# A change to a kernel

A Trainium2 kernel in raw Bass. Each change is traced through the code before it is run; then its result is given, and at the end why.

## The inputs

From the reference program:

~~~python
kernel_name = 'mk_decoder_preln_d1_seqx_r8_83f4bb'
~~~

The reference program's inputs, by name, type and shape:

~~~text
x: float32 [64, 64, 128]
ctx_768: float32 [64, 64, 96]
L0_attn_key: float32 [4, 256, 128]
L0_attn_value: float32 [4, 256, 128]
L0_attn_in_proj_weight: float32 [384, 128]
L0_attn_out_proj_weight: float32 [128, 128]
L0_xattn_Wq: float32 [128, 128]
L0_xattn_bq: float32 [128]
L0_xattn_Wk: float32 [96, 128]
L0_xattn_bk: float32 [128]
L0_xattn_Wv: float32 [96, 128]
L0_xattn_bv: float32 [128]
L0_xattn_W1: float32 [128, 256]
L0_xattn_b1: float32 [256]
L0_xattn_W2: float32 [256, 128]
L0_xattn_b2: float32 [128]
L0_ffn_wq: float32 [128, 128]
L0_ffn_wk: float32 [128, 128]
L0_ffn_wv: float32 [128, 128]
L0_ffn_wo: float32 [128, 128]
L0_ffn_w_router: float32 [128, 8]
L0_ffn_wg: float32 [8, 128, 384]
L0_ffn_wu: float32 [8, 128, 384]
L0_ffn_wd: float32 [8, 384, 128]
L0_ffn_g1: float32 [128]
L0_ffn_g2: float32 [128]
~~~

## The kernel

This version passes the check below. Parts that the changes do not touch are left out, as marked.

~~~python
from contextlib import ExitStack
import numpy as np
import concourse.bass as bass
from concourse import mybir
F32 = mybir.dt.float32
BF16 = mybir.dt.bfloat16
I32 = mybir.dt.int32
ALU = mybir.AluOpType
ACT = mybir.ActivationFunctionType
AX = mybir.AxisListType
P = 128
BATCH, SEQ, E, CE = 64, 64, 128, 96
HEADS, D = 16, 8
TOKENS = BATCH * SEQ
TILE, SUB = 512, 4
TILES = TOKENS // TILE
SUBS = TOKENS // P
EXPERTS, HIDDEN = 8, 384
HC = HIDDEN // P
FF = 256
W_GATE, W_UP, W_DOWN = 0, HIDDEN, 2 * HIDDEN
W_ALL = W_DOWN + HC * E
USED = (2 * TOKENS + EXPERTS * (P - 1)) // P
BLOCKS = USED + 1
UNROLL = 8
DUMMIES = USED - 2 * TOKENS // P
REGION = 2 * TOKENS // P
REGION_BITS = 6
assert REGION == 1 << REGION_BITS and REGION > TOKENS // P
TILES_A = 5
FULL = (2 * TILES_A * TILE - EXPERTS * (P - 1) + P - 1) // P
COVERED = (2 * TILES_A * TILE + EXPERTS * (P - 1)) // P
SEGMENTS = 2 * EXPERTS
ROW = E + 2
HELD = 4
SCALE = float(D) ** -0.5
VW = HEADS * (D + 1)
HALF = HEADS // 2
SLOTS = 4
GROUPS = HEADS // SLOTS
ROWS = P // GROUPS
QUARTER = P // 4
BANKS = 4
C_ID, C_ROT, C_LOW, C_COS, C_SIN, C_MASK, C_IOTA, C_BLK = 0, 128, 256, 384, 448, 512, 576, 584
C_ROW = C_BLK + BLOCKS
C_PAD = C_ROW + 2 * SUBS
C_NEXT = C_PAD + EXPERTS + DUMMIES
C_ALL = C_NEXT + SEGMENTS
N_FIRST_LOADS, N_LOADS = 3, 18
MOVED = 2 * SUB * 16
SCALED_FROM = 10
def slot_row(c):
    h, d = divmod(c, D)
    return h // SLOTS * ROWS + d * SLOTS + h % SLOTS
def by_slot(w):
    return w.rearrange("p (g k d) -> p g d k", g=GROUPS, d=D)
def in_slots(w):
    return w.rearrange("p (g d k) -> p g d k", g=GROUPS, d=D)
def constants():
    c = np.zeros((P, C_ALL), np.float32)
    c[:, C_ID:C_ID + P] = np.eye(P)
    half = D // 2
    for o in range(P):
        d = o % D
        if d < half:
            c[slot_row(o + half), C_ROT + slot_row(o)] = -1.0
        else:
            c[slot_row(o - half), C_ROT + slot_row(o)] = 1.0
    c[:, C_LOW:C_LOW + P] = np.triu(np.ones((P, P)), 1)
    inv = 1.0 / 10000.0 ** (np.arange(0, D, 2, dtype=np.float32) / D)
    freqs = np.einsum("i,j->ij", np.arange(SEQ, dtype=np.float32), inv)
    emb = np.concatenate([freqs, freqs], axis=-1)
    c[:, C_COS:C_COS + SEQ] = np.tile(np.repeat(np.cos(emb).T, SLOTS, axis=0), (GROUPS, 1))
    c[:, C_SIN:C_SIN + SEQ] = np.tile(np.repeat(np.sin(emb).T, SLOTS, axis=0), (GROUPS, 1))
    q, k = np.arange(P)[:, None] % SEQ, np.arange(SEQ)[None, :]
    c[:, C_MASK:C_MASK + SEQ] = np.where(k > q, -1e30, 0.0)
    c[:, C_IOTA:C_IOTA + EXPERTS] = np.arange(EXPERTS)
    c[:, C_BLK:C_BLK + BLOCKS] = np.arange(BLOCKS)
    p, sub = np.arange(P)[:, None], np.arange(SUBS)[None, :]
    for k in range(2):
        c[:, C_ROW + k * SUBS:C_ROW + (k + 1) * SUBS] = k * TOKENS + p * SUBS + sub
    c[:, C_NEXT:C_NEXT + SEGMENTS] = REGION
    c[:, C_NEXT + EXPERTS - 1] = REGION - EXPERTS * REGION
    c[:, C_PAD:C_PAD + EXPERTS + DUMMIES] = 2 * TOKENS + P * np.arange(EXPERTS + DUMMIES)[None, :] + p
    return c
SELF, CROSS, ROTARY = range(3)
KINDS = 3
JOBS = sorted(((t, k) for t in range(TILES) for k in range(KINDS)), key=lambda x: 3 * x[0] + 10 * x[1])
N_JOBS = len(JOBS)
TILE_OF, KIND_OF = [t for t, _ in JOBS], [k for _, k in JOBS]
JOB_OF = {x: n for n, x in enumerate(JOBS)}
DISTANCE = 4
assert all(JOB_OF[t, k + 1] - JOB_OF[t, k] >= DISTANCE for t in range(TILES) for k in range(KINDS - 1))
STEPS = {
    2: {SELF: (((), ("st",)), ((), ("ap",)), ((), ("xT",)), (("k",), ())),
        CROSS: (((), ("st",)), ((), ("ap", "cT")), ((), ("k",)), ((), ("xT",))),
        ROTARY: (((), ("st",)), ((), ("ap",)), ((), ("xT",)), (("k",), ("kr", "ap3")))},
    1: {SELF: ((("q",), ("v",)), ((), ()), ((), ()), ((), ())),
        CROSS: ((("q",), ("v",)), ((), ()), ((), ()), ((), ())),
        ROTARY: ((("q",), ("qr",)), ((), ("v",)), ((), ()), ((), ()))},
    -1: {SELF: (((), ()), (("oT",), ("wo",)), ((), ()), ((), ())),
         CROSS: (((), ()), (("oT",), ("h0",)), (("h1",), ()), (("ff",), ())),
         ROTARY: (((), ()), (("oT",), ("wo", "st2")), ((), ("ap2",)), ((), ("hT",)))},
    -2: {SELF: (((), ()), ((), ()), ((), ()), ((), ())),
         CROSS: (((), ()), ((), ()), ((), ()), ((), ())),
         ROTARY: (((), ("lg",)), (("c0",), ("c1", "c2")), ((), ("rk",)), (("pl",), ("s0",)))},
    -3: {SELF: (((), ()), ((), ()), ((), ()), ((), ())),
         CROSS: (((), ()), ((), ()), ((), ()), ((), ())),
         ROTARY: ((("s1",), ("s2",)), (("s3",), ()), ((), ()), ((), ()))},
}
MOVES = ("s0", "s1", "s2", "s3")
CHOICE = ("c0", "c1", "c2")
TABLES_A, TABLES_B = ("ta0", "ta1", "ta2"), ("tb0", "tb1", "tb2", "tb3", "tb4")
NOT_ON_PE = ("st", "ap", "ap3", "st2", "ap2", "pl") + CHOICE + MOVES + TABLES_A + TABLES_B
def steps_at(n, p, place):
    for away in (-3, -2, -1, 1, 2):
        if 0 <= n + away < N_JOBS and not (away == -2 and n == N_JOBS - 1 and p > 0):
            for name in STEPS[away][KIND_OF[n + away]][p][place]:
                yield name, n + away
    if n == N_JOBS - 1 and place == 1 and p < len(TABLES_A):
        yield TABLES_A[p], n
def first_steps():
    for name in ("st", "ap", "xT", "k", "q", "v"):
        yield name, 0
    for name in ("st", "ap", "xT", "k"):
        yield name, 1
LAST = N_JOBS - 1
TAIL = (
    (("oT", LAST),),
    (("c0", LAST - 2), ("wo", LAST)),
    (("c1", LAST - 2), ("st2", LAST)),
    (("c2", LAST - 2),),
    (("rk", LAST - 2),),
    (("pl", LAST - 2), ("lg", LAST - 1)),
    (("s0", LAST - 2), ("c0", LAST - 1)),
    (("s1", LAST - 2), ("c1", LAST - 1)),
    (("s2", LAST - 2), ("c2", LAST - 1)),
    (("s3", LAST - 2), ("rk", LAST - 1)),
    (("ap2", LAST), ("pl", LAST - 1)),
    (("s0", LAST - 1), ("hT", LAST)),
    (("s1", LAST - 1), ("lg", LAST)),
    (("s2", LAST - 1), ("c0", LAST)),
    (("s3", LAST - 1), ("c1", LAST)),
    (("c2", LAST),),
    (("rk", LAST),),
    (("pl", LAST),),
    (("s0", LAST), ("tb0", LAST)),
    (("s1", LAST), ("tb1", LAST)),
    (("s2", LAST), ("tb2", LAST)),
    (("s3", LAST), ("tb3", LAST)),
    (("tb4", LAST),),
)
def tail_steps(j):
    return TAIL[j + 1] if j + 1 < len(TAIL) else ()
def walk(steps, scores, shift, attend, exps):
    for n in range(N_JOBS):
        for p in range(SUB):
            following = (n, p + 1) if p < SUB - 1 else (n + 1, 0)
            if following[0] < N_JOBS:
                scores(*following)
                shift(*following)
            steps(steps_at(n, p, 0))
            if p > 0:
                attend(n, p - 1)
            elif n > 0:
                attend(n - 1, SUB - 1)
            exps(n, p)
            steps(steps_at(n, p, 1))
    attend(N_JOBS - 1, SUB - 1)
X_BANK, TAIL_BANK, Y_BANKS = 0, 1, (2, 3)
class Use:
    def __init__(self, c, bank, turn):
        self.c, self.bank, self.turn = c, bank, turn
    def filled(self):
        return self.c + 1
    def drained(self):
        return self.turn + 1
def count_uses():
    uses, norms = {}, {}
    turns = [0] * BANKS
    def new(key, bank=None):
        bank = len(uses) % BANKS if bank is None else bank
        uses[key] = Use(len(uses), bank, turns[bank])
        turns[bank] += 1
    def steps(items, bank=None):
        for name, n in items:
            if name in ("st", "st2"):
                norms[name, n] = len(norms) + 1
            if name not in NOT_ON_PE:
                new((name, n), bank)
    def exps(n, p):
        for g in range(2):
            new(("tr", n, p, g))
    steps(first_steps())
    walk(steps, lambda n, p: None, lambda n, p: None, lambda n, p: new(("att", n, p)), exps)
    held = list(turns)
    for j in range(-1, len(TAIL) - 1):
        steps(tail_steps(j), TAIL_BANK)
    return uses, norms, held
USES, NORMS, TURNS = count_uses()
THIRDS = {m: 0 for m in range(-1, len(NORMS) + 1)}
for (name, n), m in NORMS.items():
    if name == "st" and KIND_OF[n] == ROTARY:
        THIRDS[m] = TILE_OF[n] + 1
def wait(eng, sem, value):
    if value > 0:
        eng.wait_ge(sem, value)
def build(nc, a, out):
    with ExitStack() as ctx:
        _build(nc, ctx, a, out)
def _build(nc, ctx, a, out):
    def sb(name, shape, dt=F32):
        return ctx.enter_context(nc.sbuf_tensor(name, shape, dt))
    def sem(name):
        return ctx.enter_context(nc.semaphore(name))
    const = sb("const", [P, C_ALL])
    ident = const[:, C_ID:C_ID + P]
    identb = sb("identb", [P, P], BF16)
    maskb = sb("maskb", [P, SEQ], BF16)
    w_given = sb("w_given", [P, 4, P])
    w_given_f = sb("w_given_f", [P, 2, P])
    w_turned = sb("w_turned", [P, 2, P])
    w_a = sb("w_a", [P, 4, P])
    w_x = sb("w_x", [P, 3, P])
    w1 = sb("w1", [P, FF])
    w2 = sb("w2", [P, 2, P])
    w_f = sb("w_f", [P, 6, P])
    w_r = sb("w_r", [P, EXPERTS])
    cols = sb("cols", [P, 8])
    bias_qk = sb("bias_qk", [P, 2])
    w_xqk = sb("w_xqk", [P, 2, P])
    ident_slots = sb("ident_slots", [P, P])
    b2 = sb("b2", [P, E])
    w_exp = sb("w_exp", [P, EXPERTS, W_ALL])
    small = sb("small", [P, 16])
    fres = [sb(f"fres{r}", [P, SUB, E]) for r in range(4)]
    cin = [sb(f"cin{r}", [P, SUB, CE]) for r in range(2)]
    xh = sb("xh", [P, SUB, E])
    moved = [sb(f"moved{r}", [P, 2, SUB, ROW]) for r in range(2)]
    hn = [moved[r][:, 0, :, 0:E] for r in range(2)]
    hres = sb("hres", [P, SUB, E])
    stats = sb("stats", [P, SUB, 6])
    mv = [sb(f"mv{r}", [P, SUB, 2]) for r in range(2)]
    rstd = [sb(f"rstd{r}", [P, SUB]) for r in range(2)]
    rboth = [sb(f"rboth{r}", [P, SUB]) for r in range(2)]
    shift = [sb(f"shift{r}", [P, 2, SUB]) for r in range(2)]
    pt = sb("pt", [P, 4, SUB])
    xT = sb("xT", [P, TILE])
    cT = sb("cT", [CE, TILE])
    oT = sb("oT", [P, TILE])
    h1T = sb("h1T", [P, 2, TILE])
    hT = sb("hT", [P, TILE])
    qT = [sb(f"qT{r}", [P, TILE]) for r in range(2)]
    kS = [sb(f"kS{r}", [P, TILE]) for r in range(2)]
    room = [sb(f"room{r}", [P, HEADS * TILE]) for r in range(2)]
    xs = [room[0][:, HALF * TILE + t * TILE:HALF * TILE + (t + 1) * TILE].rearrange("p (s e) -> p s e", s=SUB)
          for t in range(TILES)]
    rope = room[1][:, HALF * TILE:(HALF + 4) * TILE].rearrange("p (k t) -> p k t", k=4)
    kbd = [room[r][:, 0:SLOTS * TILE].rearrange("p (h t) -> p h t", h=SLOTS) for r in range(2)]
    vbd = [sb(f"vbd{r}", [P, 2 * SUB * VW]) for r in range(2)]
    shifted = [sb(f"shifted{r}", [P, HEADS, SEQ]) for r in range(2)]
    probsT = [sb(f"probsT{r}", [P, HEADS // 2, P]) for r in range(2)]
    rmax = [sb(f"rmax{r}", [P, HEADS]) for r in range(2)]
    rden = [sb(f"rden{r}", [P, HEADS]) for r in range(2)]
    att = [sb(f"att{r}", [P, SUB, E]) for r in range(2)]
    ones = sb("ones", [P, P])
    warm = sb("warm", [P, 1])
    logits = sb("logits", [P, SUB, EXPERTS])
    top = sb("top", [P, SUB, EXPERTS])
    other = sb("other", [P, 2, SUB, EXPERTS])
    keyed = sb("keyed", [P, 2, SUB, EXPERTS])
    first_at = sb("first_at", [P, 2, SUB])
    chosen = sb("chosen", [P, 2, SUB, EXPERTS])
    sel = sb("sel", [P, SUB, EXPERTS])
    carried = sb("carried", [P, SUB + 1, EXPERTS])
    at_expert = sb("at_expert", [P, 2, SUB, EXPERTS])
    pos_f = sb("pos_f", [P, 2, SUB])
    pos_i = [sb(f"pos_i{r}", [P, 2, SUB], I32) for r in range(2)]
    gap, w1st, wsum = [sb(name, [P, SUB]) for name in ("gap", "w1st", "wsum")]
    region_at = sb("region_at", [P, EXPERTS])
    rank = sb("rank", [P, SUB + 1, EXPERTS])
    pad_at = sb("pad_at", [1, EXPERTS], I32)
    counts_i = sb("counts_i", [1, EXPERTS], I32)
    blocks_i = sb("blocks_i", [1, EXPERTS], I32)
    floors = sb("floors", [1, EXPERTS])
    marks = sb("marks", [1, 3, EXPERTS])
    marks_all = marks[:].rearrange("o k e -> o (k e)")
    done_a, covered, total = [marks[:, k, :] for k in range(3)]
    ended = sb("ended", [1, EXPERTS])
    jump = sb("jump", [1, SEGMENTS])
    ends = [sb(f"ends{k}", [1, SEGMENTS]) for k in range(2)]
    expert_at = sb("expert_at", [1, BLOCKS], I32)
# ... lines 293 to 298 left out
    def spare_pair(at, n):
        return [spare[:, at + r * n:at + (r + 1) * n] for r in range(2)]
    xb_at = SLOTS * TILE
    held_at = [xb_at + UNROLL * ROW, 6 * SLOTS * TILE // 2, 6 * SLOTS * TILE // 2 + W_DOWN, UNROLL * P]
# ... lines 303 to 312 left out
    moved_dram = nc.dram_tensor("moved_dram", [(EXPERTS * REGION + DUMMIES) * P, ROW], F32).ap()
    y_dram = nc.dram_tensor("y_dram", [2 * TOKENS + (EXPERTS + DUMMIES) * P, E], F32).ap()
    banks = ctx.enter_context(nc.psum_tensor("ps_s", [P, GROUPS, 512], F32))
    ps_s = banks[:, :, 0:SLOTS * SEQ].rearrange("p g (k s) -> p g k s", k=SLOTS)
    ring = [ctx.enter_context(nc.psum_tensor(f"ring{r}", [P, 512], F32)) for r in range(BANKS)]
# ... lines 318 to 366 left out
    PARTS = 8
# ... lines 368 to 371 left out
    def used(*key):
        return USES[key]
    chain = [0]
    def in_turn(dve, ins):
        chain[0] += 1
        ins.then_inc(dve_chain, 1)
        dve.wait_ge(dve_chain, chain[0])
    numbers = const[:, C_IOTA:C_IOTA + EXPERTS].unsqueeze(1).broadcast_to([P, SUB, EXPERTS])
    def per_expert(x):
        return x.unsqueeze(2).broadcast_to([P, SUB, EXPERTS])
    def choose_dve(dve, n):
        V, t, u = nc.vector, TILE_OF[n], used("lg", n)
        dve.wait_ge(ring_drained[u.bank], u.drained())
        for s in range(SUB):
# ... lines 386 to 395 left out
    def hot_dve(dve, n):
        V = nc.vector
        in_turn(dve, V.tensor_reduce(first_at[:, 0], keyed[:, 0], AX.X, ALU.min))
        in_turn(dve, V.tensor_tensor(chosen[:, 0], numbers, per_expert(first_at[:, 0]), ALU.is_equal))
        in_turn(dve, V.scalar_tensor_tensor(keyed[:, 1], chosen[:, 0], float(EXPERTS), keyed[:, 1], ALU.mult, ALU.add))
        in_turn(dve, V.tensor_reduce(first_at[:, 1], keyed[:, 1], AX.X, ALU.min))
        in_turn(dve, V.tensor_tensor(chosen[:, 1], numbers, per_expert(first_at[:, 1]), ALU.is_equal))
    def carry_dve(dve, n):
        V, t = nc.vector, TILE_OF[n]
        V.tensor_copy(carried[:, 0, :], region_at[:] if t == 0 else carried[:, SUB, :])
        in_turn(dve, V.tensor_tensor(sel[:], chosen[:, 0], chosen[:, 1], ALU.add))
        for s in range(SUB):
            add = V.tensor_tensor(carried[:, s + 1, :], carried[:, s, :], sel[:, s, :], ALU.add)
            if s < SUB - 1:
                in_turn(dve, add)
            else:
                add.then_inc(sel_ready, 1)
    def place_dve(dve, n):
        V, t, u = nc.vector, TILE_OF[n], used("rk", n)
        dve.wait_ge(ring_drained[u.bank], u.drained())
        in_turn(dve, V.tensor_tensor(at_expert[:], chosen[:], rank[:, 0:SUB, :].unsqueeze(1)
# ... lines 417 to 427 left out
    def row_blocks(dve, out, add):
        V = nc.vector
        in_turn(dve, V.tensor_scalar(counts_i[:], rank[0:1, SUB, :], float(add), None, ALU.add))
        in_turn(dve, V.tensor_scalar(blocks_i[:], counts_i[:], 7, None, ALU.logical_shift_right))
        in_turn(dve, V.tensor_copy(out, blocks_i[:]))
        first = const[0:1, C_IOTA:C_IOTA + EXPERTS]
        in_turn(dve, V.scalar_tensor_tensor(out, first, -float(REGION), out, ALU.mult, ALU.add))
    def sums(dve, src, n):
        V, k, b = nc.vector, 1, 0
        while k < n:
            V.tensor_copy(ends[b][:, 0:k], src[:, 0:k])
            in_turn(dve, V.tensor_tensor(ends[b][:, k:n], src[:, k:n], src[:, 0:n - k], ALU.add))
            src, b, k = ends[b], 1 - b, 2 * k
        return src[:, 0:n]
    def passed(dve, at, jumps, j):
        V, n = nc.vector, jumps.shape[1]
        block = const[0:1, C_BLK:C_BLK + j]
        sides = [past[:, k, 0:j * n].rearrange("o (j n) -> o j n", n=n) for k in range(2)]
        def wide(x):
            return x.unsqueeze(1).broadcast_to([1, j, n])
        in_turn(dve, V.tensor_tensor(sides[0], block.unsqueeze(2).broadcast_to([1, j, n]), wide(at), ALU.is_ge))
        in_turn(dve, V.tensor_tensor(sides[1], sides[0], wide(jumps), ALU.mult))
        in_turn(dve, V.reduce_sum(past_sum[:, 0, 0:j], sides[1], AX.X))
        in_turn(dve, V.tensor_tensor(past_sum[:, 1, 0:j], past_sum[:, 0, 0:j], block, ALU.add))
    def table_out(dve, lo, hi):
        V, n = nc.vector, hi - lo
        V.tensor_scalar(base_at[:, lo:hi], past_sum[:, 1, 0:n], float(P), None, ALU.mult)
        in_turn(dve, V.tensor_copy(expert_i[:, 0, 0:n], past_sum[:, 1, 0:n]))
        in_turn(dve, V.tensor_scalar(expert_i[:, 1, 0:n], expert_i[:, 0, 0:n], REGION_BITS, None,
                                     ALU.logical_shift_right))
        V.tensor_scalar(expert_at[:, lo:hi], expert_i[:, 1, 0:n], float(EXPERTS - 1), float(W_ALL),
                        ALU.min, ALU.mult).then_inc(experts_known, 1)
    def table_a_dve(dve, name):
        V = nc.vector
        if name == "ta0":
            row_blocks(dve, floors[:], 0)
            V.tensor_scalar(jump[:, 0:EXPERTS], floors[:], -1.0, float(REGION), ALU.mult, ALU.add)
            sums(dve, floors, EXPERTS)
        elif name == "ta1":
            passed(dve, ends[0][:, 0:EXPERTS], jump[:, 0:EXPERTS], FULL)
            table_out(dve, 0, FULL)
        else:
            in_turn(dve, V.tensor_scalar(ended[:], ends[0][:, 0:EXPERTS], float(FULL), None, ALU.min))
            V.tensor_copy(done_a[:, 0:1], ended[:, 0:1])
            V.tensor_tensor(done_a[:, 1:], ended[:, 1:], ended[:, 0:EXPERTS - 1], ALU.subtract)
            row_blocks(dve, covered, P - 1)
    def table_b_dve(dve, name):
        V, n = nc.vector, USED - FULL
        if name == "tb0":
            V.tensor_copy(pad_at[:], rank[0:1, SUB, :]).then_inc(pads_known, 1)
            row_blocks(dve, total, P - 1)
        elif name == "tb1":
            last = marks_all[:, 3 * EXPERTS - 1:3 * EXPERTS]
            in_turn(dve, V.tensor_tensor(jump[:], marks_all[:, 1:1 + SEGMENTS], marks_all[:, EXPERTS:], ALU.subtract))
            in_turn(dve, V.tensor_scalar(jump[:, SEGMENTS - 1:], last, -1.0, None, ALU.mult))
            in_turn(dve, V.tensor_tensor(jump[:], jump[:], const[0:1, C_NEXT:C_NEXT + SEGMENTS], ALU.add))
            in_turn(dve, V.tensor_tensor(past[:, 0, 0:SEGMENTS], marks_all[:, EXPERTS:], marks_all[:, 0:SEGMENTS],
                                         ALU.subtract))
        elif name == "tb2":
            sums(dve, past[:, 0, 0:SEGMENTS], SEGMENTS)
        elif name == "tb3":
            passed(dve, ends[1][:], jump[:], n)
        else:
            in_turn(dve, V.tensor_tensor(past_sum[:, 1, 0:n], past_sum[:, 1, 0:n],
                                         done_a[:, 0:1].broadcast_to([1, n]), ALU.add))
            table_out(dve, FULL, USED)
    def blocks(step):
        for j in range(USED):
            step(*divmod(j, UNROLL))
    def later(eng, sem_, value):
        if value > 0:
            eng.wait_ge(sem_, value)
    def there(i, c):
        return 0 <= i * UNROLL + c < USED
    g_bank = [banks[:, r, 0:HIDDEN] for r in range(2)]
    u_bank = [banks[:, 2 + r, 0:HIDDEN] for r in range(2)]
    x_bank = ring[X_BANK][:, 0:P]
    y_bank = [ring[b][:, 0:E] for b in Y_BANKS]
    first_load = COVERED + UNROLL - 2
    LOAD_AT = {first_load + 3 * t: t for t in range(TILES_A)}
    ADD_AT = {first_load + 3 * t + 2 + k: (t, k) for t in range(TILES_A) for k in range(2)}
    STORE_AT = {first_load + 3 * t + 5: t for t in range(TILES_A)}
    def y_at(t):
        if t < TILES_A:
            return y_pair[t % 2]
        sl = slice(t * SUB, (t + 1) * SUB)
        return [y_both[k][:, sl, :] for k in range(2)]
    def add_y(dve, t, k):
        V, y, sl = nc.vector, y_at(t), slice(t * SUB, (t + 1) * SUB)
        if k == 0:
            dve.wait_ge(base_ready, t + 1)
            dve.wait_ge(y_loaded[t], 32)
            V.tensor_tensor(y[0], y[0], residual[:, sl, :], ALU.add).then_inc(first_added, 1)
        else:
            dve.wait_ge(first_added, t + 1)
            V.tensor_tensor(residual[:, sl, :], y[0], y[1], ALU.add).then_inc(summed, 1)
    def load_y(eng, t):
        if 2 <= t < TILES_A:
            eng.wait_ge(summed, t - 1)
        for k in range(2):
            y_k = y_dram[k * TOKENS:(k + 1) * TOKENS].rearrange("(p s) e -> p s e", p=P)
            eng.dma_start(y_at(t)[k], y_k[:, t * SUB:(t + 1) * SUB, :]).then_inc(y_loaded[t], 16)
    def store_out(eng, t):
        eng.wait_ge(summed, t + 1)
        eng.dma_start(out_t[t], residual[:, t * SUB:(t + 1) * SUB, :]).then_inc(stored, 16)
    def experts_sp(sp):
        def store_pads():
            sp.wait_ge(pads_known, 1)
            for e in range(EXPERTS):
                at = sp.value_load(pad_at[0:1, e:e + 1], min_val=0, max_val=(EXPERTS * REGION - 1) * P)
                sp.dma_start(moved_dram[bass.ds(at, P), :], pads[:, e, :]).then_inc(pads_stored, 16)
        sp.wait_ge(experts_known, 1)
        for r in range(2):
            sp.wait_ge(rows_moved[r], MOVED * ((TILES_A + 1 - r) // 2))
        for j in range(USED):
            r = j % UNROLL
            if j == FULL - UNROLL:
                store_pads()
            if j == FULL:
                sp.wait_ge(experts_known, 2)
                for k in range(2):
                    sp.wait_ge(rows_moved[k], MOVED * TILES // 2)
                sp.wait_ge(pads_stored, 16 * (EXPERTS + DUMMIES))
            if j >= UNROLL:
                sp.wait_ge(y_stored[r], 16 * (j // UNROLL))
            at = sp.value_load(base_at[0:1, j:j + 1], min_val=0, max_val=(EXPERTS * REGION + DUMMIES - 1) * P)
            sp.dma_start(xb[r], moved_dram[bass.ds(at, P), :]).then_inc(xb_loaded[r], 16)
        for r in range(UNROLL):
            sp.wait_ge(y_stored[r], 16 * ((USED - r + UNROLL - 1) // UNROLL))
        for t in range(TILES_A, TILES):
            load_y(sp, t)
        for t in range(TILES):
            if t not in [STORE_AT[j] for j in STORE_AT if j < USED]:
                store_out(sp, t)
        sp.wait_ge(stored, 16 * TILES)
    def experts_pool(pool, steps):
        G = nc.gpsimd
        steps(tail_steps(-1))
        for j in range(USED):
            r = j % UNROLL
            pool.wait_ge(y_copied, j + 1)
            G.indirect_dma_start(out=y_dram, in_=yb[r], in_offset=None,
                                 out_offset=bass.IndirectOffsetOnAxis(ap=xb[r].bitcast(I32)[:, E:E + 1], axis=0))\
             .then_inc(y_stored[r], 16)
            steps(tail_steps(j))
    def experts_pe(pe, steps):
        mm = nc.tensor.matmul
        pe.wait_ge(experts_known, 1)
        pe.wait_ge(experts_loaded, 16 * (2 + HC))
        def expert(i, c):
            j = i * UNROLL + c
            at = expert_at[0:1, j:j + 1]
            if j == FULL:
                pe.wait_ge(experts_known, 2)
            return pe.value_load(at, min_val=0, max_val=(EXPERTS - 1) * W_ALL)
        def weights(at, column, n):
            span = (EXPERTS - 1) * W_ALL + n
            return w_exp[:].rearrange("p x c -> p (x c)")[:, column:column + span][:, bass.ds(at, n)]
        def rows_T(i, c):
            r = c % UNROLL
            pe.wait_ge(xb_loaded[r], (i + c // UNROLL) * 16 + 16)
            later(pe, xbT_copied, i * UNROLL + c)
            nc.tensor.transpose(x_bank, xb[r][:, 0:E], ident).then_inc(xbT_filled, 1)
        def gate_up(i, c):
            j, r = i * UNROLL + c, c % 2
            pe.wait_ge(xbT_copied, j + 1)
            pe.wait_ge(w_copied, j + 1)
            later(pe, h_ready, j - 1)
            for bank, column in ((g_bank, W_GATE), (u_bank, W_UP)):
                for k in range(HC):
                    w = w_held[c % HELD][:, column + k * P:column + (k + 1) * P]
                    last = mm(bank[r][:, k * P:(k + 1) * P], w, xbT[r], start=True, stop=True)
            last.then_inc(gu_filled, 1)
        def down(i, c, e):
            j, r = i * UNROLL + c, c % 2
            pe.wait_ge(h_ready, j + 1)
            later(pe, y_copied, j - 1)
            for k in range(HC):
                last = mm(y_bank[r], hh[r][:, k * P:(k + 1) * P], weights(e, W_DOWN + k * E, E),
                          start=(k == 0), stop=(k == HC - 1))
            last.then_inc(y_filled, 1)
        rows_T(0, 0)
        rows_T(0, 1)
        gate_up(0, 0)
        rows_T(0, 2)
        gate_up(0, 1)
        steps(tail_steps(-1))
        def step(i, c):
            e = expert(i, c)
            if there(i, c + 3):
                rows_T(i, c + 3)
            if there(i, c + 2):
                gate_up(i, c + 2)
            down(i, c, e)
            steps(tail_steps(i * UNROLL + c))
        blocks(step)
    def experts_act(act, steps):
        def hold_weights(i, c):
            j = i * UNROLL + c
            at = expert_at[0:1, j:j + 1]
            if j == FULL:
                act.wait_ge(experts_known, 2)
            e = act.value_load(at, min_val=0, max_val=(EXPERTS - 1) * W_ALL)
            span = (EXPERTS - 1) * W_ALL + W_DOWN
            w = w_exp[:].rearrange("p x c -> p (x c)")[:, 0:span][:, bass.ds(e, W_DOWN)]
            later(act, gu_filled, j - HELD + 1)
            nc.scalar.activation(w_held[c % HELD], w, ACT.Copy).then_inc(w_copied, 1)
        def rows_out(i, c):
            j = i * UNROLL + c
            act.wait_ge(xbT_filled, j + 1)
            later(act, gu_filled, j - 1)
            nc.scalar.activation(xbT[c % 2], x_bank, ACT.Copy).then_inc(xbT_copied, 1)
        def tanh(i, c):
            j, r = i * UNROLL + c, c % 2
            act.wait_ge(gu_filled, j + 1)
            later(act, h_ready, j - 1)
            nc.scalar.activation(th[r], g_bank[r], ACT.Tanh, scale=0.5).then_inc(tanh_ready, 1)
# ... lines 645 to 669 left out
    def experts_dve(dve, steps):
        V = nc.vector
        def gate(i, c):
            j, r = i * UNROLL + c, c % 2
            dve.wait_ge(tanh_ready, j + 1)
            V.scalar_tensor_tensor(th[r], th[r], 1.0, g_bank[r], ALU.add, ALU.mult).then_inc(gated, 1)
            later(dve, y_filled, j - 1)
            dve.wait_ge(gated, j + 1)
            V.tensor_tensor(hh[r], th[r], u_bank[r], ALU.mult).then_inc(h_ready, 1)
        def copy_y(i, c):
            r = c % UNROLL
            dve.wait_ge(y_filled, i * UNROLL + c + 1)
            later(dve, y_stored[r], (i + c // UNROLL) * 16)
            V.tensor_scalar(yb[r], y_bank[c % 2], xb[r][:, E + 1:E + 2], None, ALU.mult).then_inc(y_copied, 1)
# ... lines 684 to 686 left out
        def step(i, c):
            if there(i, c + 2):
                gate(i, c + 2)
            copy_y(i, c)
            if i * UNROLL + c in ADD_AT:
                add_y(dve, *ADD_AT[i * UNROLL + c])
            steps(tail_steps(i * UNROLL + c))
        blocks(step)
    def combine_dve(dve):
        for t in range(TILES_A, TILES):
            for k in range(2):
                add_y(dve, t, k)
# ... lines 699 to 702 left out
    def column(name, lo=0):
        return a[name][lo:lo + P].rearrange("(p o) -> p o", o=1)
    def nothing(n, p):
        pass
    @block.sync
    def _(sp):
        def load_x(t):
            sp.dma_start(xs[t], x_t[t]).then_inc(x_loaded[t], 16)
        def load_ctx(t):
            if t >= 2:
                sp.wait_ge(ring_filled, used("cT", JOB_OF[t - 2, CROSS]).filled())
            sp.dma_start(cin[t % 2][:], c_t[t]).then_inc(ctx_loaded[t % 2], 16)
        first = [(w_given[:, 0:3, :], a["L0_attn_in_proj_weight"].rearrange("(k p) e -> p k e", p=P)),
                 (const[:], a["const"]), (w_given[:, 3, :], a["L0_attn_out_proj_weight"])]
        assert len(first) == N_FIRST_LOADS
        load_x(0)
        for dst, src in first:
# ... lines 720 to 727 left out
        loads += [(cols[:, 0:1], column("L0_xattn_bq")), (cols[:, 1:2], column("L0_xattn_bk")),
# ... lines 729 to 731 left out
                  (w_r[:], a["L0_ffn_w_router"])]
        assert len(loads) == N_LOADS
        for dst, src in loads:
            sp.dma_start(dst, src).then_inc(weights_loaded, 16)
        def spread_keys(n):
            r = n % 2
            if n < 2:
                sp.wait_ge(keys_cleared[r], 2 - r)
            else:
                sp.wait_ge(scores_ready, SUB * (n - 1))
            if KIND_OF[n] == ROTARY:
                sp.wait_ge(k_rotated, TILE_OF[n] + 1)
            else:
                u = used("k", n)
                sp.wait_ge(ring_drained[u.bank], u.drained())
            for k in range(SLOTS):
                sp.dma_start(kbd[r][k:P:SLOTS, k, :], kS[r][k:P:SLOTS, :]).then_inc(kbd_loaded[r], 16)
        def store_dummies():
            sp.wait_ge(pads_ready, 1)
            for k in range(DUMMIES):
                rows = (EXPERTS * REGION + k) * P
                sp.dma_start(moved_dram[rows:rows + P, :], pads[:, EXPERTS + k, :]).then_inc(pads_stored, 16)
        def load_experts():
            sp.dma_start(w_exp[:, :, W_GATE:W_UP], a["L0_ffn_wg"].rearrange("x p h -> p x h"))\
              .then_inc(experts_loaded, 16)
            sp.dma_start(w_exp[:, :, W_UP:W_DOWN], a["L0_ffn_wu"].rearrange("x p h -> p x h"))\
              .then_inc(experts_loaded, 16)
            for k in range(HC):
                sp.dma_start(w_exp[:, :, W_DOWN + k * E:W_DOWN + (k + 1) * E],
                             a["L0_ffn_wd"][:, k * P:(k + 1) * P, :].rearrange("x p e -> p x e"))\
                  .then_inc(experts_loaded, 16)
# ... lines 763 to 780 left out
    def _(pe):
        mm = nc.tensor.matmul
        setup = banks[:, 2, :].rearrange("p (k c) -> p k c", c=P)
        def setup_first():
            pe.wait_ge(first_loaded, 16 * N_FIRST_LOADS)
            for k in range(4):
                last = nc.tensor.transpose(setup[:, k, :], w_given[:, k, :], ident)
            last.then_inc(setup_filled, 1)
            pe.wait_ge(setup_drained, 1)
# ... lines 790 to 802 left out
        def transposes(ps_g, src, rows=P):
            for s in range(SUB):
                last = nc.tensor.transpose(ps_g[0:rows, s * P:(s + 1) * P], src[:, s, :], ident)
            return last
        def values(ps_g, src, w):
            halves = w.rearrange("p (k q d) -> p q k d", q=2, d=D)
            for b in range(2 * SUB):
                for q in range(2):
                    o = ps_g[SEQ * q:SEQ * q + SEQ, b * SEQ:(b + 1) * SEQ].rearrange("p (k d) -> p k d", d=D)
                    last = mm(o, src[:, b * SEQ:(b + 1) * SEQ], halves[:, q], start=True, stop=True)
            return last
        def drained(u):
            pe.wait_ge(ring_drained[u.bank], u.drained())
        def free(u):
            wait(pe, ring_drained[u.bank], u.drained() - 1)
        def use(name, n):
            if name in NOT_ON_PE:
                return
            kind, r, t = KIND_OF[n], n % 2, TILE_OF[n]
            u = used(name, n)
            ps_g = ring[u.bank]
            if name == "xT":
                pe.wait_ge(normed, NORMS["st", n])
            elif name == "hT":
                pe.wait_ge(normed, NORMS["st2", n])
            elif name == "cT":
                pe.wait_ge(ctx_loaded[t % 2], 16 * (t // 2 + 1))
            elif name == "oT":
                drained(used("att", n, SUB - 1))
            elif name in ("wo", "h0", "h1"):
                drained(used("oT", n))
            elif name == "ff":
                drained(used("h0", n))
                drained(used("h1", n))
            elif name == "lg":
                drained(used("hT", n))
            elif name == "rk":
                pe.wait_ge(sel_ready, t + 1)
                pe.wait_ge(pool_const, 2)
            else:
                drained(used("cT" if kind == CROSS and name != "q" else "xT", n))
            free(u)
            if name == "xT":
                last = transposes(ps_g, xh)
            elif name == "cT":
                last = transposes(ps_g, cin[t % 2], CE)
            elif name == "oT":
                last = transposes(ps_g, att[r])
            elif name == "hT":
                last = transposes(ps_g, hn[t % 2])
            elif name == "wo":
                w = w_a[:, 3, :] if kind == SELF else w_f[:, 5, :]
                for s in range(SUB):
                    last = mm(ps_g[:, s * P:(s + 1) * P], oT[:, s * P:(s + 1) * P], w, start=True, stop=True)
            elif name in ("h0", "h1"):
                k = int(name[1])
                last = mm(ps_g[:], w1[:, k * P:(k + 1) * P], oT[:], start=True, stop=True)
            elif name == "ff":
                for s in range(SUB):
                    for k in range(2):
                        last = mm(ps_g[:, s * P:(s + 1) * P], h1T[:, k, s * P:(s + 1) * P], w2[:, k, :],
                                  start=(k == 0), stop=(k == 1))
            elif name == "lg":
                for s in range(SUB):
                    last = mm(ps_g[:, s * EXPERTS:(s + 1) * EXPERTS], hT[:, s * P:(s + 1) * P], w_r[:],
                              start=True, stop=True)
            elif name == "rk":
                rank = ps_g[:, 0:SUB * EXPERTS].rearrange("p (s e) -> p s e", s=SUB)
                mm(rank, const[:, C_LOW:C_LOW + P], sel[:], start=True, stop=False)
# ... lines 872 to 875 left out
            elif name == "v":
                src, w = {SELF: (xT, w_a[:, 2, :]), CROSS: (cT, w_x[0:CE, 2, :]), ROTARY: (xT, w_f[:, 2, :])}[kind]
                last = values(ps_g, src, w)
            else:
                w = {(SELF, "q"): w_a[:, 0, :], (SELF, "k"): w_a[:, 1, :], (CROSS, "q"): w_xqk[:, 0, :],
                     (CROSS, "k"): w_xqk[0:CE, 1, :], (ROTARY, "q"): w_f[:, 0, :], (ROTARY, "k"): w_f[:, 1, :],
                     (ROTARY, "qr"): w_f[:, 3, :], (ROTARY, "kr"): w_f[:, 4, :]}[kind, name]
                last = mm(ps_g[:], w, (cT if kind == CROSS and name == "k" else xT)[:], start=True, stop=True)
            last.then_inc(ring_filled, 1)
        def scores(n, p):
# ... lines 886 to 895 left out
            if p == 0:
                pe.wait_ge(kbd_loaded[r], 16 * SLOTS * (n // 2 + 1))
                if KIND_OF[n] == ROTARY:
                    pe.wait_ge(q_rotated, TILE_OF[n] + 1)
                else:
                    drained(used("q", n))
            for b in range(2):
# ... lines 903 to 908 left out
        def transpose_scores(n, p):
            pe.wait_ge(centered, n * SUB + p + 1)
            flat = shifted[p % 2][:].rearrange("p h k -> p (h k)")
            for g in range(2):
                u = used("tr", n, p, g)
                free(u)
                for k in range(4):
                    c = (4 * g + k) * P
                    last = nc.tensor.transpose(ring[u.bank][:, k * P:(k + 1) * P], flat[:, c:c + P], ident)
                last.then_inc(ring_filled, 1)
# ... lines 919 to 933 left out
        def steps(items):
            for name, n in items:
                use(name, n)
# ... lines 937 to 946 left out
    def _(act):
# ... lines 948 to 962 left out
        def apply(n):
            m, t, kind = NORMS["st", n], TILE_OF[n], KIND_OF[n]
            act.wait_ge(factors_ready, m)
            r = m % 2
            for s in range(SUB):
                bias = shift[r][:, 1 if kind == ROTARY else 0, s:s + 1]
                scale = (rboth if kind == ROTARY else rstd)[r][:, s:s + 1]
                last = nc.scalar.activation(xh[:, s, :], xs[t][:, s, :], ACT.Identity, bias=bias, scale=scale)
            last.then_inc(normed, 1)
        def apply_third(n):
            m, t = NORMS["st", n], TILE_OF[n]
            r = m % 2
            for s in range(SUB):
                last = nc.scalar.activation(fres[t % 4][:, s, :], xs[t][:, s, :], ACT.Identity,
                                            bias=shift[r][:, 0, s:s + 1], scale=rstd[r][:, s:s + 1])
            last.then_inc(third_rows, 1)
        def apply_rms(n):
            m, t = NORMS["st2", n], TILE_OF[n]
            act.wait_ge(factors_ready, m)
            wait(act, rows_moved[t % 2], MOVED * (t // 2))
            for s in range(SUB):
                last = nc.scalar.activation(hn[t % 2][:, s, :], hres[:, s, :], ACT.Copy, scale=rstd[m % 2][:, s:s + 1])
            last.then_inc(normed, 1)
        def values_out(u, n):
            act.wait_ge(ring_filled, u.filled())
            v = vbd[n % 2][:].rearrange("p (k c) -> p k c", c=2 * (D + 1))
            ps = ring[u.bank][:].rearrange("p (k c) -> p k c", c=D)
            for q in range(2):
                rows = slice(SEQ * q, SEQ * q + SEQ)
                last = nc.scalar.activation(v[rows, :, q * (D + 1):q * (D + 1) + D], ps[rows], ACT.Copy)
            last.then_inc(ring_drained[u.bank], 1)
        def use(name, n):
            kind, r = KIND_OF[n], n % 2
            if name == "ap":
                apply(n)
            elif name == "ap2":
                apply_rms(n)
            elif name == "ap3":
                apply_third(n)
            elif name in ("lg", "rk"):
                u, t = used(name, n), TILE_OF[n]
                ps = ring[u.bank][:].rearrange("p (s e) -> p s e", e=EXPERTS)
                if name == "lg":
                    wait(act, sel_ready, t)
                    act.wait_ge(ring_filled, u.filled())
                    nc.scalar.activation(logits[:], ps[:, 0:SUB, :], ACT.Copy).then_inc(ring_drained[u.bank], 1)
                else:
                    wait(act, rows_known, t)
                    act.wait_ge(ring_filled, u.filled())
                    rows = SUB + 1 if t in (TILES_A - 1, TILES - 1) else SUB
                    nc.scalar.activation(rank[:, 0:rows, :], ps[:, 0:rows, :], ACT.Copy)\
                      .then_inc(ring_drained[u.bank], 1)
                    act.wait_ge(gap_ready, t + 1)
                    nc.scalar.activation(w1st[:], gap[:], ACT.Exp).then_inc(weight_ready, 1)
            if name in MOVES + CHOICE + TABLES_A + TABLES_B or name in ("pl", "st", "ap", "ap3", "st2", "ap2", "wo", "ff", "lg", "rk", "qr", "kr") or (kind == ROTARY and name in ("q", "k")):
                return
            u = used(name, n)
            if name == "v":
                values_out(u, n)
                return
            if name == "k":
                wait(act, kbd_loaded[r], 16 * SLOTS * (n // 2))
# ... lines 1025 to 1028 left out
            elif name == "cT":
                ins = nc.scalar.activation(cT[:], ps_g[0:CE, :], ACT.Copy)
            elif name == "oT" and kind == CROSS:
                ins = nc.scalar.activation(oT[:], ps_g[:], ACT.Identity, bias=cols[:, 2:3])
            elif name == "oT":
                ins = nc.scalar.activation(oT[:], ps_g[:], ACT.Copy)
            elif name == "hT":
                ins = nc.scalar.activation(hT[:], ps_g[:], ACT.Copy)
            elif name in ("h0", "h1"):
                k = int(name[1])
                ins = nc.scalar.activation(h1T[:, k, :], ps_g[:], ACT.Relu, bias=cols[:, 3 + k:4 + k])
            elif name == "q":
                ins = (nc.scalar.activation(qT[r][:], ps_g[:], ACT.Identity, bias=bias_qk[:, 0:1]) if kind == CROSS
                       else nc.scalar.activation(qT[r][:], ps_g[:], ACT.Copy))
            elif name == "k":
                ins = (nc.scalar.activation(kS[r][:], ps_g[:], ACT.Identity, bias=bias_qk[:, 1:2]) if kind == CROSS
                       else nc.scalar.activation(kS[r][:], ps_g[:], ACT.Copy))
            ins.then_inc(ring_drained[u.bank], 1)
        def steps(items):
            for name, n in items:
                use(name, n)
# ... lines 1050 to 1074 left out
    def _(dve):
        V = nc.vector
        def shift_scores(n, p):
            pair = n * SUB + p
            dve.wait_ge(scores_ready, pair + 1)
            V.reduce_max(rmax[p % 2][:].rearrange("p (g k) -> p g k", g=GROUPS), ps_s, AX.X).then_inc(rmax_ready, 1)
            if pair >= 2:
                dve.wait_ge(ring_filled, used("tr", *divmod(pair - 2, SUB), 1).filled())
            dve.wait_ge(rmax_ready, pair + 1)
            V.tensor_tensor(shifted[p % 2][:].rearrange("p (g k) s -> p g k s", g=GROUPS), ps_s,
                            rmax[p % 2][:].rearrange("p (g k) -> p g k", g=GROUPS).unsqueeze(3)
                            .broadcast_to([P, GROUPS, SLOTS, SEQ]), ALU.subtract)\
             .then_inc(centered, 1)
        def normalise(n, p):
            r, u = n % 2, used("att", n, p)
            dve.wait_ge(ring_filled, u.filled())
            o = ring[u.bank][:, 0:VW].rearrange("p (h c) -> p h c", h=HEADS)
            V.reciprocal(rden[p % 2][:], o[:, :, D]).then_inc(rden_ready, 1)
            dve.wait_ge(rden_ready, n * SUB + p + 1)
            V.tensor_tensor(att[r][:, p, :].rearrange("p (h d) -> p h d", h=HEADS), o[:, :, 0:D],
                            rden[p % 2][:].unsqueeze(2).broadcast_to([P, HEADS, D]), ALU.mult)\
             .then_inc(ring_drained[u.bank], 1)
        def stats_of(m, src):
            wait(dve, mv_ready, m - 1)
            for s in range(SUB):
                last = V.bn_stats(stats[:, s, :], src[:, s, :])
            last.then_inc(stats_ready, 1)
            wait(dve, factors_ready, m - 2)
            dve.wait_ge(stats_ready, m)
            for s in range(SUB):
                last = V.bn_aggr(mv[m % 2][:, s, :], stats[:, s, :])
            last.then_inc(mv_ready, 1)
        def table(c):
            return const[:, c:c + SEQ].unsqueeze(1).broadcast_to([P, 2 * SUB, SEQ])
        def by_seq(ap):
            return ap.rearrange("p (b q) -> p b q", q=SEQ)
        def use(name, n):
            kind, t = KIND_OF[n], TILE_OF[n]
            if name == "st":
                if kind == SELF:
                    dve.wait_ge(x_loaded[t], 16)
                else:
                    u = used("wo" if kind == CROSS else "ff", JOB_OF[t, kind - 1])
                    dve.wait_ge(ring_drained[u.bank], u.drained())
                stats_of(NORMS["st", n], xs[t])
            elif name == "st2":
                u = used("wo", n)
                dve.wait_ge(ring_drained[u.bank], u.drained())
                stats_of(NORMS["st2", n], hres)
            elif name == "c0":
                choose_dve(dve, n)
            elif name == "c1":
                hot_dve(dve, n)
            elif name == "c2":
                carry_dve(dve, n)
            elif name == "pl":
                place_dve(dve, n)
            elif name in TABLES_A:
                table_a_dve(dve, name)
            elif name in TABLES_B:
                table_b_dve(dve, name)
            elif name in ("wo", "ff", "qr", "kr") or (kind == ROTARY and name in ("q", "k")):
                u = used(name, n)
                if name == "ff":
                    dve.wait_ge(b2_added, t + 1)
                elif name == "wo" and kind == ROTARY:
                    wait(dve, base_ready, t)
                    dve.wait_ge(third_rows, t + 1)
# ... lines 1143 to 1149 left out
                by_sub = ps_g[:].rearrange("p (s e) -> p s e", s=SUB)
                if name == "ff" or name == "wo" and kind == SELF:
                    V.tensor_tensor(xs[t], by_sub, xs[t], ALU.add).then_inc(drained, 1)
                elif name == "wo":
                    V.tensor_tensor(hres[:], by_sub, fres[t % 4][:], ALU.add).then_inc(drained, 1)
                else:
                    k = ("q", "qr", "k", "kr").index(name)
                    V.tensor_tensor(by_seq(rope[:, k, :]), by_seq(ps_g[:]), table(C_SIN if k % 2 else C_COS), ALU.mult)\
                     .then_inc(drained, 1)
        def steps(items):
            for name, n in items:
                use(name, n)
# ... lines 1162 to 1188 left out
    def _(pool):
        G = nc.gpsimd
# ... lines 1191 to 1197 left out
        def step(out_, x, y, op, last=None):
            wait(pool, pool_step, count[0])
            ins = G.tensor_tensor(out_, x, y, op)
            ins.then_inc(pool_step, 1)
            count[0] = count[0] + 1
            if last is not None:
                pool.wait_ge(pool_step, count[0])
                pool.sem_inc(last, 1)
        def layer_norm(m, both):
# ... lines 1207 to 1214 left out
            if both:
# ... lines 1216 to 1220 left out
                step(shift[r][:, 1, :], zero, pt[:, 3, :], ALU.subtract, factors_ready)
            else:
                step(shift[r][:, 0, :], zero, pt[:, 3, :], ALU.subtract, factors_ready)
        def rms(m):
            r = m % 2
            var, mean = mv[r][:, :, 1], mv[r][:, :, 0]
            pool.wait_ge(mv_ready, m)
            wait(pool, normed, m - 2)
            wait(pool, third_rows, THIRDS[m - 2])
            step(pt[:, 0, :], mean, mean, ALU.mult)
            step(pt[:, 1, :], pt[:, 0, :], var, ALU.add)
            step(pt[:, 2, :], pt[:, 1, :], eps6, ALU.add)
            step(rstd[r][:], pt[:, 2, :], neg_half, ALU.pow, factors_ready)
        def use(name, n):
            kind, t, r = KIND_OF[n], TILE_OF[n], n % 2
            if name == "st":
                layer_norm(NORMS["st", n], kind == ROTARY)
            elif name == "st2":
                rms(NORMS["st2", n])
            elif name == "ap" and kind == CROSS:
                pool.wait_ge(normed, NORMS["st", n])
                G.tensor_tensor(xs[t], xs[t], b2[:].unsqueeze(1).broadcast_to([P, SUB, E]),
                                ALU.add).then_inc(b2_added, 1)
            elif name == "ap2":
                G.tensor_tensor(xs[t], hres[:], xs[t], ALU.add).then_inc(base_ready, 1)
                pool.wait_ge(normed, NORMS["st2", n])
                wait(pool, rows_moved[t % 2], MOVED * (t // 2))
                G.tensor_copy(moved[t % 2][:, 1, :, 0:E], hn[t % 2]).then_inc(doubled, 1)
# ... lines 1249 to 1256 left out
            elif name in ("qr", "kr"):
                u = used(name, n)
                pool.wait_ge(ring_drained[u.bank], u.drained())
                if name == "kr":
                    wait(pool, kbd_loaded[r], 16 * SLOTS * (n // 2))
                    G.tensor_tensor(kS[r][:], rope[:, 2, :], rope[:, 3, :], ALU.add).then_inc(k_rotated, 1)
                else:
                    G.tensor_tensor(qT[r][:], rope[:, 0, :], rope[:, 1, :], ALU.add).then_inc(q_rotated, 1)
        def steps(items):
            for name, n in items:
                use(name, n)
# ... lines 1268 to 1290 left out
INPUTS = ["x", "ctx_768", "L0_attn_in_proj_weight", "L0_attn_out_proj_weight",
# ... lines 1292 to 1295 left out
def kernel(**inputs):
# ... lines 1297 to 1303 left out
    args = {n[3:]: nc.dram_tensor(n, v.shape, _mybir.dt.from_np(v.dtype), kind="ExternalInput").ap()
            for n, v in arrays.items()}
    out = nc.dram_tensor("out", (BATCH, SEQ, E), F32, kind="ExternalOutput").ap()
    build(nc, args, out)
    r = _run(nc, [arrays], core_ids=[0])
    return r.results[0]["out"]
~~~

## The check

Each version is built for the chip and then run in the instruction-level simulator with its race detector on. The run must end, and the outputs must be finite and agree with the reference within bounds. A version can fail by a data race, a semaphore race, a deadlock, NaN or inf, wrong values, a read of memory that it has not written, or a refusal by the build. The simulator fills memory that was never written with NaN and refuses most reads of bytes that still belong to an earlier tile.

## Change 1, to the kernel above

~~~diff
--- before.py
+++ after.py
@@ -125,33 +125,36 @@
     for name in ("st", "ap", "xT", "k"):
         yield name, 1
 LAST = N_JOBS - 1
-TAIL = (
-    (("oT", LAST),),
-    (("c0", LAST - 2), ("wo", LAST)),
-    (("c1", LAST - 2), ("st2", LAST)),
-    (("c2", LAST - 2),),
-    (("rk", LAST - 2),),
-    (("pl", LAST - 2), ("lg", LAST - 1)),
-    (("s0", LAST - 2), ("c0", LAST - 1)),
-    (("s1", LAST - 2), ("c1", LAST - 1)),
-    (("s2", LAST - 2), ("c2", LAST - 1)),
-    (("s3", LAST - 2), ("rk", LAST - 1)),
-    (("ap2", LAST), ("pl", LAST - 1)),
-    (("s0", LAST - 1), ("hT", LAST)),
-    (("s1", LAST - 1), ("lg", LAST)),
-    (("s2", LAST - 1), ("c0", LAST)),
-    (("s3", LAST - 1), ("c1", LAST)),
-    (("c2", LAST),),
-    (("rk", LAST),),
-    (("pl", LAST),),
-    (("s0", LAST), ("tb0", LAST)),
-    (("s1", LAST), ("tb1", LAST)),
-    (("s2", LAST), ("tb2", LAST)),
-    (("s3", LAST), ("tb3", LAST)),
-    (("tb4", LAST),),
-)
+TAIL_AT = {
+    -1: (("oT", LAST),),
+    0: (("c0", LAST - 2),),
+    1: (("wo", LAST), ("c1", LAST - 2)),
+    2: (("c2", LAST - 2),),
+    3: (("st2", LAST),),
+    4: (("rk", LAST - 2),),
+    5: (("lg", LAST - 1),),
+    6: (("pl", LAST - 2), ("s0", LAST - 2)),
+    7: (("s1", LAST - 2), ("c0", LAST - 1)),
+    8: (("s2", LAST - 2), ("c1", LAST - 1)),
+    9: (("s3", LAST - 2), ("c2", LAST - 1)),
+    11: (("rk", LAST - 1),),
+    12: (("ap2", LAST),),
+    13: (("pl", LAST - 1), ("s0", LAST - 1)),
+    14: (("s1", LAST - 1), ("hT", LAST)),
+    15: (("s2", LAST - 1), ("lg", LAST)),
+    16: (("s3", LAST - 1), ("c0", LAST)),
+    17: (("c1", LAST),),
+    18: (("c2", LAST),),
+    20: (("rk", LAST),),
+    22: (("pl", LAST), ("s0", LAST)),
+    23: (("s1", LAST), ("tb0", LAST)),
+    24: (("s2", LAST), ("tb1", LAST), ("tb2", LAST)),
+    25: (("s3", LAST), ("tb3", LAST)),
+    26: (("tb4", LAST),),
+}
+assert max(TAIL_AT) < FULL - 4
 def tail_steps(j):
-    return TAIL[j + 1] if j + 1 < len(TAIL) else ()
+    return TAIL_AT.get(j, ())
 def walk(steps, scores, shift, attend, exps):
     for n in range(N_JOBS):
         for p in range(SUB):
@@ -194,7 +197,7 @@
     steps(first_steps())
     walk(steps, lambda n, p: None, lambda n, p: None, lambda n, p: new(("att", n, p)), exps)
     held = list(turns)
-    for j in range(-1, len(TAIL) - 1):
+    for j in range(-1, FULL):
         steps(tail_steps(j), TAIL_BANK)
     return uses, norms, held
 USES, NORMS, TURNS = count_uses()
~~~

### Trace

1. The hunks, in order.
 - Hunk 1 replaces the tuple `TAIL` (entry k used at block j = k-1) with the dictionary `TAIL_AT`, keyed by j from -1 to 26. It moves steps on TAIL_BANK (ring[1]), the routing buffers (logits, rank, carried, marks), `moved`, and the semaphores pads_known, experts_known, sel_ready, rows_known and rows_moved.
 - It also adds `assert max(TAIL_AT) < FULL - 4` and makes `tail_steps` a dictionary lookup.
 - Hunk 2 changes the counting loop in `count_uses` from `range(-1, len(TAIL) - 1)` to `range(-1, FULL)`.

2. Constants. TILES_A = 5 and TILE = 512 give 2\*5\*512 = 5120, and EXPERTS\*(P-1) = 1016.
 - FULL = (5120 - 1016 + 127)//128 = 4231//128 = 33.
 - COVERED = 6136//128 = 47, and USED = (8192 + 1016)//128 = 71.
 - The assertion reads 26 < 29, so it holds at import. `FULL` is defined above the dictionary.

3. Does the new counting loop cover every tail step? `range(-1, 33)` visits -1 to 32, and the largest key is 26. Absent keys 10, 19 and 21 return `()`. Every key is counted once.

4. Is the order of uses in TAIL_BANK kept?
 - The PE steps before the change run oT(L), wo(L), rk(L-2), lg(L-1), rk(L-1), hT(L), lg(L), rk(L).
 - After it they are oT at -1, wo at 1, rk at 4, lg at 5, rk at 11, hT at 14, lg at 15, rk at 20. The sequence is identical.
 - So `Use.c`, `Use.turn` and the `filled()`/`drained()` values are unchanged. PE executes them in the same program order, and `free(u)` still waits for the preceding drain of the bank.

5. Are any tail producers now behind their consumers?
 - c0, c1, c2 of L-2 sit at 0, 1, 2, and rk(L-2) at 4 waits `sel_ready`.
 - pl(L-2) at 6 follows rk at 4, and s0(L-2) shares step 6. pl precedes s0 in the tuple, but Pool and DVE are separate queues; the semaphore lines for s0 are left out.
 - lg(L-1) at 5 now precedes pl(L-2) at 6. The ACT copy into `logits` waits `wait(act, sel_ready, t)`, which c2(L-2) at 2 supplies. It does not wait on pl, so no cycle appears there.
 - rk(L-1) at 11 waits `rows_known`. Its increment is in the unprinted part of `place_dve`; pl(L-2) at 6 is earlier on DVE.
 - ap2(L) at 12 waits `rows_moved[1]` for MOVED\*3, tiles 1, 3 and 5. Tile 5 is L-2, whose moves end at 9 on Pool, ahead of Pool's own ap2 at 12.
 - hT at 14 waits `normed` from ap2 at 12. lg(L) at 15, c0(L) at 16, c2(L) at 18, rk(L) at 20 and pl(L) at 22 follow in dependency order.

6. The tables: tb0 moves from j = 17 (index 18 of the old tuple) to j = 23, and tb4 from 21 to 26. Two SP waits depend on these.
 - tb0 holds `V.tensor_copy(pad_at[:], rank[0:1, SUB, :]).then_inc(pads_known, 1)`, the only printed increment of pads_known.
 - tb4 calls `table_out(dve, FULL, USED)`, which raises experts_known to 2.

7. Does SP reach the pads_known wait too early? In `experts_sp`, `if j == FULL - UNROLL: store_pads()` fires at j = 33 - 8 = 25. `store_pads` begins with `sp.wait_ge(pads_known, 1)`. It stands before the load of block 25, `sp.dma_start(xb[r], moved_dram[...]).then_inc(xb_loaded[r], 16)`. Hence SP cannot issue the load of block 25 until tb0 has run on DVE.

8. What does DVE need before tb0? In `experts_dve`, `step` runs `gate(i, c + 2)`, then `copy_y(i, c)`, then `steps(tail_steps(i * UNROLL + c))`. At j = 23 (i = 2, c = 7), the queue holds the gate of block 25, then copy_y of 23, then tb0. `there(2, 9)` gives 25 < 71, so the gate is emitted.

9. What does the gate of block 25 wait on?
 - `dve.wait_ge(tanh_ready, j + 1)` is tanh_ready >= 26.
 - tanh of block 25 on ACT does `act.wait_ge(gu_filled, j + 1)`, so gu_filled >= 26.
 - gu_filled rises once per gate_up on PE. The gate_up of 25 does `pe.wait_ge(xbT_copied, 26)`.
 - `rows_out` for 25 on ACT waits xbT_filled >= 26, from the transpose in `rows_T`.
 - `rows_T` for block 25, called from PE step 22 as `rows_T(2, 9)`, waits `xb_loaded[1]` >= (2 + 9//8)\*16 + 16 = 64.
 - xb_loaded[1] receives 16 from each of blocks 1, 9, 17 and 25. With three loads it holds 48, so 64 needs the load of block 25.

10. Closing the loop: SP's load of 25 waits for pads_known; pads_known waits for tb0 on DVE; tb0 stands behind the gate of 25 in DVE's queue; that gate waits on block 25's load. The Trainium skill states that VectorE is a strict FIFO and that a semaphore wait holds the issuing sequencer, so tb0 cannot pass the gate and SP cannot pass store_pads.

11. Is the same cycle absent in the old placement? There tb0 was at j = 17, behind the gate of block 19. SP issues the loads up to 24 without pads_known, so that gate was satisfiable. The last placement with the gate at block 24 or lower is j = 22; j = 23 is one too late.

12. Can some unprinted line break the cycle? The omitted part of `experts_dve` (684 to 686) lies before `step` and cannot move tb0, because `step` and `blocks(step)` are printed. The omitted part of `experts_act` decides only ACT order; ACT cannot create tanh_ready 26 earlier than gu_filled 26. The 16-increment chain on xb_loaded is printed in full for SP.

13. The experts_known wait at j = 33: tb4 at DVE step 26 stands behind the gate of block 28, whose load precedes SP's j = 33 wait. PE waits for experts_known 2 at expert(33), and ACT in hold_weights of block 33; block 28 needs neither unless ACT holds weights at least five blocks ahead. The assertion guards this wait but not the pads wait.

14. Weighing: steps 3, 4 and 5 show no break in bank counts or printed producer order. The cycle of steps 7 to 10 holds on every schedule, since it consists only of in-order queues and printed waits. The forecast is that the run stops with SP at pads_known, PE at xb_loaded[1] >= 64 and DVE at tanh_ready >= 26.

Verdict before the run: it deadlocks (chance of passing: 3 in 100).

### Result

The version deadlocked.

~~~text
DeadlockException: Deadlock detected!
simulate(): machine quiescent with 6 timeline(s) still parked — deadlock:
  Core 0: DVE waits for ACT, ACT waits for PE, PE waits for SP, SP waits for DVE.
  Core 0: DVE is stuck at I-16423 (TensorScalarPtr, kernel.py:678): tanh_ready (Sem176) is 24 and must be >= 25. ACT I-13398 (Activation, kernel.py:647) would add 1, but comes 8 instructions after I-13379, where ACT is stuck; 46 more instructions would add to it.
  Core 0: ACT is stuck at I-13379 (EventSemaphore, just before kernel.py:642): xbT_filled (Sem173) is 25 and must be >= 26. PE I-9663 (Matmult, kernel.py:593) would add 1, but comes 1 instruction after I-9662, where PE is stuck; 45 more instructions would add to it.
  Core 0: PE is stuck at I-9662 (EventSemaphore, just before kernel.py:593): xb_loaded1 (Sem158) is 48 and must be >= 64. SP I-749 (DMACopy, kernel.py:557) would add 16, but comes 44 instructions after I-624, where SP is stuck; 5 more instructions would add to it.
  Core 0: SP is stuck at I-624 (TensorLoad, kernel.py:540): pads_known (Sem153) is 0 and must be >= 1. DVE I-16452 (TensorCopy, kernel.py:480) would add 1, but comes 18 instructions after I-16423, where DVE is stuck.
  Core 0: PL is stuck at I-17791 (RegisterMove, just before kernel.py:572): y_copied (Sem181) is 22 and must be >= 23. DVE I-16429 (TensorScalarPtr, kernel.py:686) would add 1, but comes 4 instructions after I-16423, where DVE is stuck; 48 more instructions would add to it.
~~~

## Trying a fix

Step 10 found the ring. Its numbers: SP at pads_known 0, PE at xb_loaded1 48 of 64, ACT at xbT_filled 25 of 26. DVE stops one block earlier, at tanh_ready 24 of 25, because PE places `rows_T` of 25 before `gate_up` of 24. The pads wait must follow load 26.

~~~diff
--- before.py
+++ after.py
@@ -545,5 +545,5 @@
         for j in range(USED):
             r = j % UNROLL
-            if j == FULL - UNROLL:
+            if j == FULL - 4:
                 store_pads()
             if j == FULL:
~~~

At DVE step 23, `tb0` stands behind the gate of block 25, which through PE's order needs load 26. SP now issues loads through 28 before waiting for pads_known, leaving two loads of slack. The pad stores still precede the pads_stored wait at block 33, and their count is unchanged. `tb4` at 26 needs load 29, also before that wait. The risk is unprinted ACT order, or a race in the last routing steps that the deadlock hid. Chance of passing: 89 in 100.

The patched version passed the check.

The pass confirms that the pads wait in SP was the blocked link and that the later routing steps still run; it says nothing of a chip, where the patched version was not run. It cures the fault. It gives up part of the pad stores' lead: they are issued four loads before the `pads_stored` wait instead of eight. "tb0" reads `rank` with no wait of its own and relies on waits ahead of it in DVE's queue, such as the one at the head of `place_dve`.

## Why change 1 failed

The deciding rule, from the code and the message: an in-order queue may not wait for an increment that depends on its own later instruction, even through three other queues. Before the change "tb0" stood at 17, behind gates that need only blocks SP loads without the pads. The waits are real semaphore waits on in-order queues, so a chip would hang too (not run).

The trace in hindsight. Steps 7 to 10 decided it: the load of block 25 behind `pads_known`, "tb0" behind DVE's gate.

Step 11 is false: "The last placement with the gate at block 24 or lower is j = 22; j = 23 is one too late." PE step 22 runs `rows_T` for 25 before `gate_up` for 24, so the gate of 24 already cannot pass; j = 21 is the last place clear of this cycle and 23 is two too late (not run).

Step 14 is false at "DVE at tanh_ready >= 26": DVE stops one step earlier, at >= 25.

The result settles step 12: no omitted line breaks the cycle. The left-out ACT order put `rows_out` of 25 ahead of the tanh of 24. In step 13 the block whose load "tb4" needs is 29 by PE's order, still ahead of the wait at 33; the patched version passed that wait.

To carry over. When steps are moved later in a software-pipelined loop, check every wait on their semaphores in another queue, counting the blocks each queue runs ahead: here PE's transpose three ahead and DVE's gate two ahead, against the block at which SP waits.
